# Moving the layernorm mean and variance arithmetic from the Vector engine to GpSimd, with its semaphores

A Trainium2 kernel in raw Bass, reviewed for correctness before it was run.

## The reference

~~~python
import numpy as np
import jax
import jax.numpy as jnp
def _softmax(x, axis=-1):
    return jax.nn.softmax(x, axis=axis)
def _gelu(x):
    return jax.nn.gelu(x, approximate=True)
def _silu(x):
    return jax.nn.silu(x)
def _sigmoid(x):
    return jax.nn.sigmoid(x)
def _layernorm(x, axis=-1, eps=1e-05):
    m = jnp.mean(x, axis=axis, keepdims=True)
    v = jnp.var(x, axis=axis, keepdims=True)
    return (x - m) / jnp.sqrt(v + eps)
def _scatter_add(tgt, idx, src, axis=0):
    return tgt.at[idx].add(src)
def _segment_sum(src, seg, n):
    return jax.ops.segment_sum(src, seg, n)
kernel_name = 'mk_adj_ffn_d1_adj_r2_c25afa'
def setup_inputs(seed: int=0):
    np.random.seed(seed)
    _w = jnp.asarray
    def _rec_inputs():
        import jax
        import jax.numpy as jnp
        _gk = jax.random.key(seed)
        x = 7.22e-05 + 1 * jax.random.normal(jax.random.fold_in(_gk, 1), (16, 512, 128), jnp.float32)
        _a = jax.random.bernoulli(jax.random.fold_in(_gk, 2), 0.00390625, (512, 512))
        _a = jnp.logical_or(_a, jnp.swapaxes(_a, -1, -2))
        _a = jnp.logical_or(_a, jnp.eye(512, dtype=bool))
        _af = _a.astype(jnp.float32)
        _af = _af * jax.random.uniform(jax.random.fold_in(_gk, 3), (512, 512), jnp.float32, 0.05, 0.000976562)
        adj = _af
        return (x, adj)
    x, adj = _rec_inputs()
    def _L0_gnn_setup():
        import jax, jax.numpy as jnp
        import numpy as np
        N_STEPS = 8
        SPATIAL_SCALE = 1.0
        key = jax.random.key(seed)
        ks = jax.random.split(key, 6)
        B, N, D = (32, 512, 128)
        x = jax.random.normal(ks[0], (B, N, D), dtype=jnp.float32)
        adj_mx = jax.random.uniform(ks[1], (N, N), dtype=jnp.float32) / N
        alpha_train = jnp.ones((N,), dtype=jnp.float32)
        w = jnp.eye(D, dtype=jnp.float32) + 0.01 * jax.random.normal(ks[2], (D, D), dtype=jnp.float32)
        d = jax.random.uniform(ks[3], (D,), dtype=jnp.float32)
        fc_in_w = jax.random.normal(ks[4], (D, D), dtype=jnp.float32) * (1.0 / np.sqrt(D))
        fc_in_b = jnp.zeros((D,), dtype=jnp.float32)
        return {'x': x, 'adj_mx': adj_mx, 'alpha_train': alpha_train, 'w': w, 'd': d, 'fc_in_w': fc_in_w, 'fc_in_b': fc_in_b, 'vt': 0}
    _L0_gnn_all = _L0_gnn_setup()
    _L0_gnn_in = {k: v for k, v in _L0_gnn_all.items() if k in ('alpha_train', 'w', 'd', 'fc_in_w', 'fc_in_b')}
    del _L0_gnn_all
    def _L0_ffn_setup():
        import jax, jax.numpy as jnp
        import numpy as np
        NUM_EXPERTS = 8
        TOP_K = 2
        B, S, D = (8, 4096, 128)
        def _moe(tokens, router_w, w1, b1, w2, b2):
            N = tokens.shape[0]
            E = router_w.shape[0]
            logits = tokens.astype(jnp.float32) @ router_w.astype(jnp.float32).T
            probs = jax.nn.softmax(logits, axis=-1)
            rw, re = jax.lax.top_k(probs, TOP_K)
            if TOP_K > 1:
                rw = rw / jnp.maximum(rw.sum(-1, keepdims=True), 1e-12)
            rw = rw.astype(tokens.dtype)
            combine = jnp.zeros((N, E), tokens.dtype).at[jnp.arange(N)[:, None], re].set(rw)
            out = tokens
            for e in range(E):
                h = jax.nn.gelu(tokens @ w1[e] + b1[e], approximate=False)
                y = h @ w2[e] + b2[e]
                out = out + combine[:, e:e + 1] * y
            return out
        key = jax.random.key(seed)
        ks = jax.random.split(key, 4)
        scale = 1.0 / np.sqrt(D).astype(np.float32)
        return {'input_embeddings': jax.random.normal(ks[0], (B, S, D), jnp.float32), 'router_w': jax.random.normal(ks[1], (NUM_EXPERTS, D), jnp.float32) * scale, 'w1': jax.random.normal(ks[2], (NUM_EXPERTS, D, D), jnp.float32) * scale, 'b1': jnp.zeros((NUM_EXPERTS, D), jnp.float32), 'w2': jax.random.normal(ks[3], (NUM_EXPERTS, D, D), jnp.float32) * scale, 'b2': jnp.zeros((NUM_EXPERTS, D), jnp.float32)}
    _L0_ffn_all = _L0_ffn_setup()
    _L0_ffn_in = {k: v for k, v in _L0_ffn_all.items() if k in ('router_w', 'w1', 'b1', 'w2', 'b2')}
    del _L0_ffn_all
    return {'x': x, 'adj': adj, 'L0_gnn_alpha_train': _L0_gnn_in['alpha_train'], 'L0_gnn_w': _L0_gnn_in['w'], 'L0_gnn_d': _L0_gnn_in['d'], 'L0_gnn_fc_in_w': _L0_gnn_in['fc_in_w'], 'L0_gnn_fc_in_b': _L0_gnn_in['fc_in_b'], 'L0_ffn_router_w': _L0_ffn_in['router_w'], 'L0_ffn_w1': _L0_ffn_in['w1'], 'L0_ffn_b1': _L0_ffn_in['b1'], 'L0_ffn_w2': _L0_ffn_in['w2'], 'L0_ffn_b2': _L0_ffn_in['b2']}
def reference(x, adj, L0_gnn_alpha_train, L0_gnn_w, L0_gnn_d, L0_gnn_fc_in_w, L0_gnn_fc_in_b, L0_ffn_router_w, L0_ffn_w1, L0_ffn_b1, L0_ffn_w2, L0_ffn_b2):
    import jax
    import jax.numpy as jnp
    def _L0_gnn_ref(x, adj_mx, alpha_train, w, d, fc_in_w, fc_in_b, vt):
        import jax, jax.numpy as jnp
        import numpy as np
        N_STEPS = 8
        SPATIAL_SCALE = 1.0
        x0 = jax.lax.stop_gradient(x)
        h = jnp.einsum('bnd,ed->bne', x, fc_in_w) + fc_in_b
        alph = jax.nn.sigmoid(alpha_train)[:, None]
        d_clamped = jnp.clip(d, 0.0, 1.0)
        w_eff = w * d_clamped @ w.T
        dt = jnp.float32(SPATIAL_SCALE / N_STEPS)
        def euler_step(h, _):
            ax = jnp.einsum('nm,bmd->bnd', adj_mx, h)
            f = alph * 0.5 * (ax - h) + h @ w_eff - h + x0
            return (h + dt * f, None)
        h, _ = jax.lax.scan(euler_step, h, None, length=N_STEPS)
        return h
    def _L0_ffn_ref(input_embeddings, router_w, w1, b1, w2, b2):
        import jax, jax.numpy as jnp
        import numpy as np
        NUM_EXPERTS = 8
        TOP_K = 2
        B, S, D = (8, 4096, 128)
        def _moe(tokens, router_w, w1, b1, w2, b2):
            N = tokens.shape[0]
            E = router_w.shape[0]
            logits = tokens.astype(jnp.float32) @ router_w.astype(jnp.float32).T
            probs = jax.nn.softmax(logits, axis=-1)
            rw, re = jax.lax.top_k(probs, TOP_K)
            if TOP_K > 1:
                rw = rw / jnp.maximum(rw.sum(-1, keepdims=True), 1e-12)
            rw = rw.astype(tokens.dtype)
            combine = jnp.zeros((N, E), tokens.dtype).at[jnp.arange(N)[:, None], re].set(rw)
            out = tokens
            for e in range(E):
                h = jax.nn.gelu(tokens @ w1[e] + b1[e], approximate=False)
                y = h @ w2[e] + b2[e]
                out = out + combine[:, e:e + 1] * y
            return out
        b, s, d = input_embeddings.shape
        tokens = input_embeddings.reshape(b * s, d)
        return _moe(tokens, router_w, w1, b1, w2, b2).reshape(b, s, d)
    x = x + _L0_gnn_ref(_layernorm(x, axis=-1), adj, L0_gnn_alpha_train, L0_gnn_w, L0_gnn_d, L0_gnn_fc_in_w, L0_gnn_fc_in_b, 0)
    x = x + _L0_ffn_ref(_layernorm(x, axis=-1), L0_ffn_router_w, L0_ffn_w1, L0_ffn_b1, L0_ffn_w2, L0_ffn_b2)
    return x
_drawn_inputs = setup_inputs
def setup_inputs(seed=0):
    import zlib
    import numpy as np
    out = dict(_drawn_inputs(seed))
    spreads = {'L0_gnn_alpha_train': (1.0, 0.6),
     'L0_gnn_fc_in_b': (0.0, 0.1),
     'L0_ffn_b1': (0.0, 0.446),
     'L0_ffn_b2': (0.0, 0.307)}
    factors = {'adj': 3.03}
    for name, (base, spread) in spreads.items():
        noise = np.random.default_rng([zlib.crc32(name.encode()), seed]).standard_normal(out[name].shape)
        drawn = base * np.exp(spread * noise) if base else spread * noise
        out[name] = jnp.asarray(drawn.astype(out[name].dtype))
    for name, factor in factors.items():
        out[name] = (out[name] * factor).astype(out[name].dtype)
    return out
~~~

## The kernel before

This version passed the check below.

Parts that the change does not touch are left out, as marked.

~~~python
import concourse.bass as bass
from concourse import mybir
from contextlib import ExitStack
from math import comb as binomial
FP32 = mybir.dt.float32
F32R = mybir.dt.float32r
I32 = mybir.dt.int32
ALU = mybir.AluOpType
ACT = mybir.ActivationFunctionType
AX = mybir.AxisListType
P = 128
STEPS = 8
DT = 1.0 / STEPS
EPS = 1e-5
BABY = 3
LAG = 5
RING = 6
def build(nc, x, adj, alpha, w, d, fc_w, fc_b, router_w, w1, b1, w2, b2, comb_rows, x0_rows, out):
    B, N, D = x.shape
    E = router_w.shape[0]
    NT = N // P
    GB = 2
    GROUPS = B // GB
    T = NT * GB
    ITEMS = GB * E
    W = GB * D
    C = 2 * E
    R = 32
    H = N // 2
    K = STEPS + 1
    assert D == P and K == BABY * BABY and N == 512
    ctx = ExitStack()
    with ctx:
        def sb(name, shape, dt=FP32):
            return ctx.enter_context(nc.sbuf_tensor(name, shape, dt))
        def sem(name):
            return ctx.enter_context(nc.semaphore(name))
# ... lines 38 to 43 left out
        LT = sb("LT", [P, BABY, 2, NT, N], F32R)
        M = sb("M", [P, 2, BABY, BABY, D], F32R)
# ... lines 46 to 61 left out
        GT = sb("GT", [P, GB, BABY, 2, N], F32R)
        y1s = GT[:, 1].rearrange("p i s n -> p (i s n)")[:, 0:2 * T * D] \
            .rearrange("p (s t b c) -> p s t b c", s=2, t=NT, b=GB)
        Q = sb("Q", [P, BABY, NT, GB, D])
# ... lines 66 to 69 left out
        SK = scr[:, 0]
        crep = scr[:, 1]
        z = scr[:, 0, 0:T, :].rearrange("p (t b) c -> p t b c", b=GB)
        res = scr[:, 1, 0:T, :].rearrange("p (t b) c -> p t b c", b=GB)
        bn = sb("bn", [P, 2, T, 6])
        mv = sb("mv", [P, 2, 3, T])
        ve = sb("ve", [P, 2, T])
        rstd = sb("rstd", [P, 2, T])
        shift = sb("shift", [P, T])
# ... lines 79 to 110 left out
        bank = [ctx.enter_context(nc.psum_tensor(f"bank{i}", [P, 512], FP32)) for i in range(8)]
# ... lines 112 to 118 left out
        set_own = sem("set_own")
        lnat_summed = sem("lnat_summed")
        lnat_ready, lnat_hi, lnat_lo = sem("lnat_ready"), sem("lnat_hi"), sem("lnat_lo")
        wt_ready, weff_mm = sem("wt_ready"), sem("weff_mm")
        pow_mm, pow_ready = sem("pow_mm"), sem("pow_ready")
        lt_mm, lt_hi, lt_lo = sem("lt_mm"), sem("lt_hi"), sem("lt_lo")
        fr_mm, crep_mm, crep_ready = sem("fr_mm"), sem("crep_mm"), sem("crep_ready")
        m_sum, m_hi, m_lo = sem("m_sum"), sem("m_hi"), sem("m_lo")
        ones_ready, v2_mm, v2_read = sem("ones_ready"), sem("v2_mm"), sem("v2_read")
        wsp_hi = sem("wsp_hi")
        small_ready, b2_zero = sem("small_ready"), sem("b2_zero")
        x_in = [sem(f"x_in{b}") for b in range(GB)]
        xg_copied = sem("xg_copied")
        ln_own = [sem("ln1_own"), sem("ln2_own")]
        ln_ve = [sem("ln1_ve"), sem("ln2_ve")]
        ln_rstd = [sem("ln1_rstd"), sem("ln2_rstd")]
        x0_ready = sem("x0_ready")
        x0_hi, x0_lo = sem("x0_hi"), sem("x0_lo")
        x0t_mm, x0t_hi, x0t_lo = sem("x0t_mm"), sem("x0t_hi"), sem("x0t_lo")
        x0_kept, x0q_in, x0_turned = sem("x0_kept"), sem("x0q_in"), sem("x0_turned")
        gt_mm, gt_hi, gt_lo = sem("gt_mm"), sem("gt_hi"), sem("gt_lo")
        q_mm, q_ready = sem("q_mm"), sem("q_ready")
        y2_hi, y2_lo = sem("y2_hi"), sem("y2_lo")
        y1_mm, y1_add = sem("y1_mm"), sem("y1_add")
        y1_hi, y1_lo = sem("y1_hi"), sem("y1_lo")
        xq_ready = sem("xq_ready")
        h8_mm, x1_add = sem("h8_mm"), sem("x1_add")
        z_ready, res_ready = sem("z_ready"), sem("res_ready")
        zt_mm, zt_hi, zt_lo = sem("zt_mm"), sem("zt_hi"), sem("zt_lo")
        zt_moved = sem("zt_moved")
        lg_mm, rt_own, rt_pre, rt_tanh, comb_ready = (sem(n) for n in ("lg_mm", "rt_own", "rt_pre", "rt_tanh", "comb_ready"))
        rep_mm = sem("rep_mm")
        ct_high = sem("ct_high")
        comb_stored = sem("comb_stored")
        rep_in = [sem(f"rep_in{k}") for k in range(5)]
        up_mm, gelu_done, sc_ready = sem("up_mm"), sem("gelu_done"), sem("sc_ready")
        sc_hi, down_mm = sem("sc_hi"), sem("down_mm")
        sc_lo = sem("sc_lo")
        yt_copied, ot_mm = sem("yt_copied"), sem("ot_mm")
        out_add = sem("out_add")
        out_stored = sem("out_stored")
        LN_OWN = T + 2
        RT_OWN = 17
        MASKED = -3.0e38
        GT_BANK = [2, 3, 0, 1]
        Y1_BANK = [2, 3, 0, 1]
        H8_BANK = [4, 5, 6, 7]
        REP_ITEMS = [0, 2, 6, 8, 14]
        REP_BANK, REP_PE = [3, 7], 6
        Z_SCALE, Z_ITEM = 4, 10
        UP_BANK, SUM_BANK = [4, 5, 6], [0, 1]
        X0_BANK, X0_SETUP = [0, 5], [6, 7]
        CREP_BANK, FR_BANK, V2_BANK = [1, 2, 3], [2, 0, 7], 2
        ZT_FIRST = [7, 6]
        ZT_BANK, OT_BANK, LG_BANK = [7, 3], [2, 6], 7
        x_v = x.rearrange("(g b) (t p) c -> g b p t c", b=GB, p=P)
        out_v = out.rearrange("(g b) (t p) c -> g b p t c", b=GB, p=P)
# ... lines 176 to 187 left out
        def _(sp):
# ... lines 189 to 231 left out
            def expert_weights(h, g=None, more=False):
# ... lines 233 to 238 left out
                if more:
                    keep_x0(g + 1)
                if g is not None:
                    sp.wait_ge(q_ready, T * g + T)
                else:
                    sp.wait_ge(sc_ready, ITEMS * h)
                sp.wait_ge(comb_stored, 64 * h + 64)
                if g is not None:
                    replicate(h, 0, 2, 0, 0)
                    if more:
# ... lines 249 to 251 left out
                replicate(h, 2, 2, 0, 6)
                if g is not None:
                    sp.wait_ge(h8_mm, NT * g + NT)
                replicate(h, 3, 6, 1, 0)
# ... lines 256 to 267 left out
                store(g - 1)
            expert_weights(GROUPS - 1)
            store(GROUPS - 1)
            sp.wait_ge(out_stored, 1 + 32 * GROUPS)
        @block.gpsimd
        def _(pool):
            nc.gpsimd.memset(ident[:, :], 0.0).then_inc(pool_own, 1)
            pool.wait_ge(pool_own, 1)
            nc.gpsimd.affine_select(out=ident[:, :], in_=ident[:, :], compare_op=ALU.not_equal, fill=1.0,
                                    base=0, pattern=[[-1, P]], channel_multiplier=1).then_inc(pool_const, 1)
            nc.gpsimd.iota(rank_i[:, :, :], pattern=[[0, T], [-1, E]], base=E, channel_multiplier=0)
            nc.gpsimd.memset(b2_raw, 0.0).then_inc(b2_zero, 1)
            nc.gpsimd.memset(nhalf[:, :], -0.5).then_inc(pool_own, 1)
            pool.wait_ge(pool_own, 2)
            nc.gpsimd.tensor_copy(rank[:, :, :], rank_i[:, :, :]).then_inc(pool_const, 1)
            def inverse_root(n, g):
                pool.wait_ge(ln_ve[n], g + 1)
                nc.gpsimd.tensor_tensor(rstd[:, n, :], ve[:, n, :], nhalf[:, :], ALU.pow).then_inc(ln_rstd[n], 1)
                if n == 0:
                    pool.wait_ge(ln_rstd[0], 2 * g + 1)
                    nc.gpsimd.tensor_tensor(shift[:, :], mv[:, 0, 0, :], rstd[:, 0, :], ALU.mult).then_inc(ln_rstd[0], 1)
            def residual(h):
                pool.wait_ge(z_ready, GB * h + GB)
                pool.wait_ge(out_add, 1 + GB * h)
                nc.gpsimd.tensor_tensor(res, x1, z, ALU.add).then_inc(res_ready, 1)
            inverse_root(0, 0)
            def iteration(g, first=False, final=False):
                if not first:
                    residual(g - 1)
                if not final:
                    inverse_root(0, g + 1)
                inverse_root(1, g)
            iteration(0, first=True)
            with pool.Fori(1, GROUPS - 1) as g:
                iteration(g)
            iteration(GROUPS - 1, final=True)
            residual(GROUPS - 1)
        @block.scalar
        def _(act):
# ... lines 307 to 310 left out
            def scale_x0(g):
                act.wait_ge(ln_rstd[0], 2 * g + 2)
                for t in range(T):
                    last = nc.scalar.activation(x0[:, t // GB, t % GB, :], xn[:, t // GB, t % GB, :], ACT.Identity,
# ... lines 315 to 320 left out
            def copy_x(g):
                act.wait_ge(x0_ready, g + 1)
                if not (isinstance(g, int) and g == 0):
                    act.wait_ge(xq_ready, g)
                high(xg[:, :, :, :], xn[:, :, :, :]).then_inc(xg_copied, 1)
# ... lines 326 to 391 left out
            def experts(h, g=None, more=False):
                for i in range(ITEMS):
# ... lines 394 to 397 left out
                    nc.scalar.activation(hid[:, i % 2, :], bank[UP_BANK[i % 3]][:, :], ACT.Gelu,
                                         bias=cols[:, B1_COL + e:B1_COL + e + 1]).then_inc(gelu_done, 1)
                    if i == 1 and g is None:
                        copy_comb(h)
                    if i >= 1:
                        item_high(h, i - 1)
                    if i == Z_ITEM + 1 and g is not None:
                        high_z(g, 0)
                    if i == ITEMS - 4:
                        copy_sum(h, 0)
                    if i == Z_ITEM + 2 and g is not None:
                        high_z(g, 1)
                item_high(h, ITEMS - 1)
                if more:
                    high_turned(g + 1)
                copy_sum(h, 1)
                if g is not None and not more:
                    route_tanh(g)
            def iteration(g, first=False, final=False):
                if not first:
                    move_zt(g - 1)
                    high_gt(g, 3, 3)
                for p in range(2):
                    act.wait_ge(q_ready, T * g + NT * (p + 1))
                    high(y2s[:, 0, 2 * p:2 * p + 2], Q[:, 2, 2 * p:2 * p + 2]).then_inc(y2_hi, 1)
                    if p == 0 and not first:
                        copy_comb(g - 1)
                    if p == 0 and not final:
                        scale_x0(g + 1)
                        high_x0(g + 1)
                for t in range(NT):
                    act.wait_ge(y1_add, NT * g + t + 1)
                    high(y1s[:, 0, t], y1[:, t]).then_inc(y1_hi, 1)
                if not final:
                    copy_x(g + 1)
                if first:
# ... lines 434 to 440 left out
                else:
                    experts(g - 1, g, not final)
                    if not final:
                        high_gt(g + 1, 0, 0)
                        route_tanh(g)
                        for k in range(1, 3):
                            high_gt(g + 1, k, k)
            iteration(0, first=True)
            with act.Fori(1, GROUPS - 1) as g:
                iteration(g)
            iteration(GROUPS - 1, final=True)
            move_zt(GROUPS - 1)
            experts(GROUPS - 1)
        @block.vector
        def _(dve):
            v = nc.vector
            def low(dst, src, hi):
                return v.tensor_tensor(dst, src, hi.bitcast(FP32), ALU.subtract)
            def ln_stats(n, g, src, t):
                v.bn_stats(bn[:, n, t, :], src[:, t // GB, t % GB, :]).then_inc(ln_own[n], 1)
            def ln_var(n, g):
                mean_e, mean_o = bn[:, n, :, 1], bn[:, n, :, 4]
                if n == 0 and not (isinstance(g, int) and g == 0):
                    dve.wait_ge(ln_rstd[0], 2 * g)
                dve.wait_ge(ln_own[n], LN_OWN * g + T)
                v.tensor_tensor(mv[:, n, 1, :], mean_e, mean_o, ALU.subtract)
                v.tensor_tensor(mv[:, n, 2, :], bn[:, n, :, 2], bn[:, n, :, 5], ALU.add)
                v.tensor_tensor(mv[:, n, 0, :], mean_e, mean_o, ALU.add).then_inc(ln_own[n], 1)
                dve.wait_ge(ln_own[n], LN_OWN * g + T + 1)
                v.tensor_tensor(mv[:, n, 1, :], mv[:, n, 1, :], mv[:, n, 1, :], ALU.mult)
                v.tensor_scalar(mv[:, n, 0, :], mv[:, n, 0, :], -0.5, None, ALU.mult)
                v.tensor_scalar(mv[:, n, 2, :], mv[:, n, 2, :], 1.0 / D, EPS, ALU.mult, ALU.add).then_inc(ln_own[n], 1)
                dve.wait_ge(ln_own[n], LN_OWN * g + T + 2)
                v.scalar_tensor_tensor(out=ve[:, n, :], in0=mv[:, n, 1, :], scalar=0.25, in1=mv[:, n, 2, :],
                                       op0=ALU.mult, op1=ALU.add).then_inc(ln_ve[n], 1)
            def norm_x_stats(g, b):
                dve.wait_ge(x_in[b], 16 * g + 16)
                for t in range(NT):
                    ln_stats(0, g, xn, t * GB + b)
            def normalise(n, dst, src, t):
                return v.tensor_scalar(dst[:, t // GB, t % GB, :], src[:, t // GB, t % GB, :],
                                       mv[:, n, 0, t:t + 1], rstd[:, n, t:t + 1], ALU.add, ALU.mult)
            def scale_first_x0():
                dve.wait_ge(ln_rstd[0], 1)
                for t in range(T):
                    last = normalise(0, x0, xn, t)
                last.then_inc(x0_ready, 1)
            def scale_z(g, b, half):
                if b == 0 and half == 0:
                    dve.wait_ge(ln_rstd[1], g + 1)
                for t in (2 * half, 2 * half + 1):
                    last = normalise(1, z, x1, GB * t + b)
                if half == 1:
# ... lines 494 to 527 left out
            dve.wait_ge(sig_exp, 1)
            step(v.tensor_scalar(node[:, 1, :], node[:, 0, :], 1.0, None, ALU.add))
            step(v.reciprocal(node[:, 2, :], node[:, 1, :]))
            v.tensor_scalar(node[:, 3, :], node[:, 2, :], DT * 0.5, None, ALU.mult).then_inc(node_ready, 1)
            step(v.tensor_scalar(node[:, 0, :], node[:, 2, :], -DT * 0.5, 1.0 - DT, ALU.mult, ALU.add))
            dve.wait_ge(pool_const, 1)
            def diagonal(t):
                dve.wait_ge(adj_scaled, t + 1)
                diag = Lnat[:, t, t * P:(t + 1) * P]
                v.scalar_tensor_tensor(out=diag, in0=ident[:, :], scalar=node[:, 0, t:t + 1],
                                       in1=diag, op0=ALU.mult, op1=ALU.add).then_inc(lnat_ready, 1)
            def low_natural(t):
                dve.wait_ge(lnat_hi, t + 1)
                low(Lns[:, 1, t], Lnat[:, t, :], Lns[:, 0, t]).then_inc(lnat_lo, 1)
            for t in range(NT):
                diagonal(t)
                if t >= 1:
                    low_natural(t - 1)
            low_natural(NT - 1)
            low_lt(0)
            dve.wait_ge(rows_t, 2)
            dve.wait_ge(w_t, 1)
            v.tensor_copy(cols[:, NT:], bank[1][:, 2 * P:2 * P + E + 2 + E]).then_inc(cols_ready, 1)
            dve.wait_ge(cols_ready, 2)
            step(v.tensor_scalar(dclip[:, :], cols[:, D_COL:D_COL + 1], 0.0, 1.0, ALU.max, ALU.min))
            v.tensor_copy(wT[:, 0, :], bank[1][:, 0:P])
            v.tensor_scalar(wT[:, 1, :], bank[1][:, 0:P], dclip[:, :], None, ALU.mult).then_inc(wt_ready, 1)
            for b in range(GB):
                norm_x_stats(0, b)
            ln_var(0, 0)
            dve.wait_ge(weff_mm, 1)
            v.tensor_scalar(Rp[:, 0, :], bank[1][:, P:2 * P], DT, None, ALU.mult).then_inc(pow_ready, 1)
            low_lt(1, [0])
            v.tensor_scalar(ident_dt, ident[:, :], DT, None, ALU.mult)
            v.tensor_scalar(ones[:, :], ident[:, :], 0.0, 1.0, ALU.mult, ALU.add).then_inc(ones_ready, 1)
            scale_first_x0()
            power_out(1, 2, 1, bank[3])
            low_lt(1, [1])
            for t in range(2):
                v.tensor_reduce(node[:, 4, t:t + 1], Lnat[:, t, :], AX.X, ALU.add)
            power_out(2, 3, 2, bank[3])
            for b in range(GB):
                low_x0(0, b)
            low_lt(1, [2])
            for t in range(2, NT):
                last = v.tensor_reduce(node[:, 4, t:t + 1], Lnat[:, t, :], AX.X, ALU.add)
            last.then_inc(lnat_summed, 1)
            power_out(3, 5, 4, bank[1])
            def sum_powers(i):
                for k in range(STEPS - i):
                    last = v.scalar_tensor_tensor(out=SK[:, k, :], in0=Rp[:, i - 1, :], scalar=DT * binomial(k + i, i),
                                                  in1=ident_dt if i == 1 else SK[:, k, :],
                                                  op0=ALU.mult, op1=ALU.add)
                step(last)
            def evacuate_crep(c):
                dve.wait_ge(crep_mm, c + 1)
                for r in range(BABY):
                    k = STEPS - (BABY * c + r)
                    last = v.tensor_scalar(crep[:, k, :], bank[CREP_BANK[c]][:, r * D:(r + 1) * D],
                                           float(binomial(STEPS, k)), None, ALU.mult)
                last.then_inc(crep_ready, 1)
            dve.wait_ge(pow_ready, 4)
# ... lines 590 to 600 left out
            both = ident[:, 0:2 * R].rearrange("p (k r) -> p k r", r=R)
            v.tensor_tensor(pick[:, :, :], both[:, :, 0:E], both[:, :, E:2 * E], ALU.add)
            v.tensor_reduce(quarters[:, :, :], ident[:, :].rearrange("p (b h r) -> p b h r", b=GB, r=R), AX.X, ALU.add)
            first = P - R
            v.tensor_scalar(rts[:, 0:first], ident[:, 0:first], 0.0, None, ALU.mult)
            v.tensor_scalar(rts[:, first + C:], ident[:, C:], 0.0, None, ALU.mult)
            step(v.tensor_copy(rts[:, first:first + E], cols[:, RT_COL:RT_COL + E]))
            low(rts[:, first + E:first + C], cols[:, RT_COL:RT_COL + E], rts[:, first:first + E])
            for c in range(BABY):
                dve.wait_ge(fr_mm, c + 1)
                for r in range(BABY):
                    k = STEPS - (BABY * c + r)
                    src = bank[FR_BANK[c]][:, r * D:(r + 1) * D]
                    if k == STEPS:
                        last = v.tensor_copy(SK[:, k, :], src)
                    else:
                        last = v.scalar_tensor_tensor(out=SK[:, k, :], in0=src, scalar=float(binomial(STEPS, k)),
                                                      in1=ident_dt if k == STEPS - 1 else SK[:, k, :],
                                                      op0=ALU.mult, op1=ALU.add)
                last.then_inc(m_sum, 1)
                if c == 0:
                    low_lt(2, [0])
                else:
                    low_gt(0, 2 * c - 1, 1 + c)
            for b in range(GB):
                norm_x_stats(1, b)
            ln_var(0, 1)
            dve.wait_ge(m_hi, 1)
            low(M[:, 1], SK.rearrange("p (j i) c -> p j i c", i=BABY), M[:, 0]).then_inc(m_lo, 1)
            low_lt(2, [1])
            def bias_term(i):
                cj = crep.rearrange("p (j i) c -> p j i c", i=BABY)
                for t in range(NT):
                    last = v.scalar_tensor_tensor(out=bias[:, t], in0=cj[:, :, i, :], scalar=node[:, 3 + i, t:t + 1],
                                                  in1=cj[:, :, 0, :] if i == 1 else bias[:, t],
                                                  op0=ALU.mult, op1=ALU.add)
                step(last)
            dve.wait_ge(crep_ready, BABY)
            dve.wait_ge(lnat_summed, 1)
            bias_term(1)
            dve.wait_ge(v2_mm, 1)
            v.tensor_tensor(v2_diag, bank[V2_BANK][:, :].rearrange("p (t c) -> p t c", c=P),
                            ident[:, :].unsqueeze(1).to_broadcast([P, NT, P]), ALU.mult).then_inc(v2_read, 1)
            dve.wait_ge(v2_read, 1)
            step(v.tensor_reduce(node[:, 5, :], v2_diag, AX.X, ALU.add))
            low_lt(2, [2])
            bias_term(2)
# ... lines 648 to 651 left out
            def split_b2():
                dve.wait_ge(b2_in, 16 * 3 * (P // R))
                step(v.tensor_copy(b2_high.bitcast(F32R), b2_raw[:, 1]))
                step(v.tensor_tensor(b2_high, b2_raw[:, 1], b2_high, ALU.subtract))
                step(v.tensor_copy(b2_top.bitcast(F32R), b2_raw[:, 0]))
                step(v.tensor_tensor(b2_top, b2_top, b2_high, ALU.add))
                for b in range(GB):
                    for half in range(2):
                        last = v.tensor_scalar(b2s[:, b, half, :], b2_top, quarters[:, b, half:half + 1], None, ALU.mult)
                last.then_inc(small_ready, 1)
            def per_token(k):
# ... lines 663 to 668 left out
            def route_start(h):
                dve.wait_ge(lg_mm, h + 1)
                routed(h, 1, v.transpose(lgT[:, :, :].rearrange("p t r -> p (t r)"), bank[LG_BANK][:, 0:H]))
                lg = lgT[:, :, 0:C].rearrange("p t (s e) -> p t e s", s=2)
                routed(h, 2, v.tensor_reduce(rt[:, 2], lg, AX.X, ALU.add))
                routed(h, 3, v.tensor_reduce(rm[:, 0, :], rt[:, 2], AX.X, ALU.max))
                routed(h, 4, v.tensor_tensor(rt[:, 0], rt[:, 2], per_token(0), ALU.subtract))
            def route_on(h, part):
                if part == 0:
                    routed(h, 5, v.scalar_tensor_tensor(out=rt[:, 5], in0=rt[:, 0], scalar=0.0, in1=rank[:, :, :],
                                                        op0=ALU.is_equal, op1=ALU.mult))
                    routed(h, 6, v.tensor_reduce(rm[:, 1, :], rt[:, 5], AX.X, ALU.max))
                    routed(h, 7, v.tensor_tensor(rt[:, 3], rt[:, 5], per_token(1), ALU.is_equal))
                    routed(h, 8, v.scalar_tensor_tensor(out=rt[:, 1], in0=rt[:, 3], scalar=MASKED, in1=rt[:, 0],
                                                        op0=ALU.mult, op1=ALU.add))
                    v.tensor_reduce(rm[:, 3, :], rt[:, 1], AX.X, ALU.max).then_inc(rt_pre, 1)
                elif part == 1:
                    dve.wait_ge(rt_pre, h + 1)
                    routed(h, 9, v.tensor_tensor(rt[:, 2], rt[:, 1], per_token(3), ALU.subtract))
                    routed(h, 10, v.scalar_tensor_tensor(out=rt[:, 5], in0=rt[:, 2], scalar=0.0, in1=rank[:, :, :],
                                                        op0=ALU.is_equal, op1=ALU.mult))
                    routed(h, 11, v.tensor_reduce(rm[:, 2, :], rt[:, 5], AX.X, ALU.max))
                    v.tensor_tensor(rt[:, 4], rt[:, 5], per_token(2), ALU.is_equal).then_inc(rt_own, 1)
                elif part == 2:
                    dve.wait_ge(rt_tanh, h + 1)
                    v.tensor_scalar(rm[:, 5, :], rm[:, 4, :], -0.5, 0.5, ALU.mult, ALU.add)
                    routed(h, 13, v.tensor_scalar(rm[:, 6, :], rm[:, 4, :], 0.5, 0.5, ALU.mult, ALU.add))
                    v.tensor_tensor(rt[:, 0], rt[:, 3], per_token(5), ALU.mult)
                    routed(h, 14, v.tensor_tensor(rt[:, 5], rt[:, 4], per_token(6), ALU.mult))
                else:
                    routed(h, 15, v.tensor_tensor(cc[:, :, 3, :], rt[:, 0], rt[:, 5], ALU.add))
                    routed(h, 16, v.tensor_copy(cc[:, :, 0:4:2, :].bitcast(F32R), twice(cc[:, :, 3, :])))
                    routed(h, 17, v.tensor_tensor(cc[:, :, 1, :], cc[:, :, 3, :], cc[:, :, 0, :], ALU.subtract))
                    if not (isinstance(h, int) and h == 0):
                        dve.wait_ge(comb_stored, 64 * h)
                        dve.wait_ge(ct_high, h)
# ... lines 705 to 708 left out
            def add_out(h, b):
# ... lines 710 to 712 left out
                v.tensor_tensor(outs[:, b, :, :], bank[OT_BANK[b]][:, :].rearrange("p (t c) -> p t c", c=D),
                                res[:, :, b, :], ALU.add).then_inc(out_add, 1)
            def scale_item(h, i, by_pe):
                dve.wait_ge(gelu_done, ITEMS * h + i + 1)
                if by_pe:
                    dve.wait_ge(rep_mm, i + 1)
                elif i in REP_ITEMS:
                    dve.wait_ge(rep_in[REP_ITEMS.index(i)], 16 * h + 16)
                if i >= 3:
                    wait_low(dve, h, i - 3)
                v.tensor_tensor(scaled[:, i % 3, :], hid[:, i % 2, :], bank[REP_BANK[i % 2]][:, :] if by_pe else rep(i),
                                ALU.mult).then_inc(sc_ready, 1)
            def item_low(h, i):
                dve.wait_ge(sc_hi, ITEMS * h + i + 1)
                low(scs[:, i % RING, 1, :], scaled[:, i % 3, :], scs[:, i % RING, 0, :]).then_inc(sc_lo, 1)
            def experts(h, g=None, more=False):
                for i in range(ITEMS):
                    scale_item(h, i, g is None and i < REP_PE)
                    if i >= 1:
                        item_low(h, i - 1)
                    if i == 1 and g is not None:
                        ln_var(1, g)
                    if Z_SCALE <= i < Z_SCALE + 4 and g is not None:
                        scale_z(g, (i - Z_SCALE) // 2, (i - Z_SCALE) % 2)
                    if i in (Z_ITEM + 1, Z_ITEM + 2) and g is not None:
                        low_z(g, i - Z_ITEM - 1)
                item_low(h, ITEMS - 1)
                add_out(h, 0)
                if g is not None:
                    route_start(g)
                if more:
                    for b in range(GB):
                        low_turned(g + 1, b)
                    route_on(g, 0)
                    low_gt(g + 1, 0, 0)
                elif g is not None:
                    for part in range(4):
                        route_on(g, part)
# ... lines 751 to 755 left out
            def iteration(g, first=False, final=False):
                if not first and not final:
                    for b in range(GB):
                        norm_x_stats(g + 1, b)
                if not first:
                    low_gt(g, 3, 3)
                def low_y2(p):
                    dve.wait_ge(y2_hi, 2 * g + p + 1)
                    low(y2s[:, 1, 2 * p:2 * p + 2], Q[:, 2, 2 * p:2 * p + 2],
                        y2s[:, 0, 2 * p:2 * p + 2]).then_inc(y2_lo, 1)
                if not first:
                    dve.wait_ge(res_ready, g)
                for i in range(T):
                    b, t = q_tile(i)
                    dve.wait_ge(q_mm, T * g + i + 1)
                    src = bank[GT_BANK[i % 4]][:, 0:BABY * D].rearrange("p (j c) -> p j c", c=D)
                    v.tensor_tensor(Q[:, :, t, b, :], src, bias[:, t], ALU.add).then_inc(q_ready, 1)
                    if not first and i < 2:
                        route_on(g - 1, 2 + i)
                    if first and i in (1, 3):
                        low_weights(i // 2)
                    if not first and not final and i == 2:
                        ln_var(0, g + 1)
                    if i == T - 3:
                        low_y2(0)
                    if not final and i == T - 2:
                        low_x0(g + 1, 0)
                low_y2(1)
                if not final:
                    low_x0(g + 1, 1)
                def low_y1(t):
                    dve.wait_ge(y1_hi, NT * g + t + 1)
                    low(y1s[:, 1, t], y1[:, t], y1s[:, 0, t]).then_inc(y1_lo, 1)
                for t in range(NT):
                    dve.wait_ge(y1_mm, NT * g + t + 1)
                    if t == 0:
                        dve.wait_ge(y2_lo, 2 * g + 2)
                    v.tensor_tensor(y1[:, t], bank[Y1_BANK[t]][:, 0:W].rearrange("p (b c) -> p b c", c=D),
                                    Q[:, 1, t], ALU.add).then_inc(y1_add, 1)
                    if t >= 1:
                        low_y1(t - 1)
                low_y1(NT - 1)
                dve.wait_ge(xg_copied, g + 1)
                dve.wait_ge(q_ready, T * g + T)
                v.tensor_tensor(Q[:, 0], Q[:, 0], xg[:, :, :, :], ALU.add).then_inc(xq_ready, 1)
                if not first and not final:
                    for b in range(GB):
                        turn_x0(g + 1, b)
                def x1_stats(t):
                    dve.wait_ge(x1_add, NT * g + t + 1)
                    for b in range(GB):
                        ln_stats(1, g, x1, GB * t + b)
                dve.wait_ge(xq_ready, g + 1)
                for t in range(NT):
                    dve.wait_ge(h8_mm, NT * g + t + 1)
                    v.tensor_tensor(x1[:, t], bank[H8_BANK[t]][:, 0:W].rearrange("p (b c) -> p b c", c=D),
                                    Q[:, 0, t], ALU.add).then_inc(x1_add, 1)
                    if t >= 1:
                        x1_stats(t - 1)
                x1_stats(NT - 1)
                if first:
                    ln_var(1, g)
                    for b in range(GB):
                        low_x0t(g + 1, b)
                    split_b2()
                    for b in range(GB):
                        for half in range(2):
                            scale_z(g, b, half)
                    for k in range(2):
                        low_gt(g + 1, k, k)
                    for b in range(GB):
                        low_z(g, b, ZT_FIRST)
                    low_gt(g + 1, 2, 2)
                    route_start(g)
                    route_on(g, 0)
                    route_on(g, 1)
                else:
                    experts(g - 1, g, not final)
            iteration(0, first=True)
            with dve.Fori(1, GROUPS - 1) as g:
                iteration(g)
            iteration(GROUPS - 1, final=True)
            experts(GROUPS - 1)
        @block.tensor
        def _(pe):
# ... lines 841 to 864 left out
            def power_tile(k, a):
                for t in range(NT):
                    if k == 1 and a == 0:
                        pe.wait_ge(lt_lo, t + 1)
                    c = slice(a * P, (a + 1) * P)
# ... lines 870 to 925 left out
            for m in range(NT):
                for k in range(2):
                    last = pe.matmul(bank[V2_BANK][:, :], ones[:, :], LT[:, 1, k, m, :],
                                     start=(m == 0 and k == 0), stop=(m == NT - 1 and k == 1))
            last.then_inc(v2_mm, 1)
            power_tile(2, 2)
# ... lines 932 to 971 left out
            def experts(h, g=None, more=False):
                for s in range(ITEMS + LAG):
                    if s < ITEMS:
                        b, e = s // E, s % E
                        if s >= 3:
                            pe.wait_ge(gelu_done, ITEMS * h + s - 2)
                        elif g is not None:
                            pe.wait_ge(x1_add, NT * g + s + 1)
                        elif UP_BANK[s] in OT_BANK:
# ... lines 981 to 983 left out
                        mm3(bank[UP_BANK[s % 3]][:, :], w1s[:, 0, e, :], w1s[:, 1, e, :],
                            zT[:, 0, b, :], zT[:, 1, b, :], True, True).then_inc(up_mm, 1)
                        if s == 1 and g is None:
                            pe.wait_ge(ct_high, h + 1)
                            replicate(h, 0)
                        if 1 <= s < REP_PE and g is None:
                            replicate(h, s)
                    i = s - LAG
                    if i >= 0:
# ... lines 993 to 996 left out
                        if e == 0:
                            for half in range(2):
                                pe.matmul(bank[SUM_BANK[b]][:, half * H:(half + 1) * H], b2s[:, b, half, :], combT[:, :],
                                          start=False, stop=False)
                    if s in (Z_ITEM, Z_ITEM + 1) and g is not None:
                        transpose_z(g, s - Z_ITEM)
                    if s == ITEMS - 1:
# ... lines 1004 to 1011 left out
                if more:
                    nodes_product(1)
                    nodes_product(2)
            def iteration(g, first=False, final=False):
                if not first:
                    nodes_product(3)
# ... lines 1018 to 1064 left out
_INS = ['x', 'adj', 'L0_gnn_alpha_train', 'L0_gnn_w', 'L0_gnn_d', 'L0_gnn_fc_in_w', 'L0_gnn_fc_in_b',
        'L0_ffn_router_w', 'L0_ffn_w1', 'L0_ffn_b1', 'L0_ffn_w2', 'L0_ffn_b2']
def kernel(**inputs):
# ... lines 1068 to 1073 left out
    for name in _INS:
        a = _np.ascontiguousarray(inputs[name])
        arrays[f"in_{name}_dram"] = a
        args.append(nc.dram_tensor(f"in_{name}_dram", a.shape, _mybir.dt.from_np(a.dtype), kind="ExternalInput").ap())
    shape = arrays["in_x_dram"].shape
    E, (B, N) = inputs["L0_ffn_router_w"].shape[0], shape[0:2]
    args.append(nc.dram_tensor("comb_rows", (B // 2, 2, E, N), _mybir.dt.float32, kind="Internal").ap())
    args.append(nc.dram_tensor("x0_rows", (2, N, shape[2]), _mybir.dt.float32, kind="Internal").ap())
    args.append(nc.dram_tensor("out_0_dram", shape, _mybir.dt.float32, kind="ExternalOutput").ap())
# ... lines 1083 to 1086 left out
~~~

## The change

The Vector engine keeps only the `bn_stats` calls. The small per-token arithmetic that turns them into a negated mean and a variance plus epsilon moves to GpSimd, directly in front of the inverse root that already runs there. `ln_own` now counts only the statistics, a new `ln_sums` pair orders the GpSimd steps, and the Vector engine waits on `ln_rstd` before it overwrites the statistics of the previous group. The aim is to take a chain of short dependent instructions off the busy Vector queue.

~~~diff
--- before.py
+++ after.py
@@ -130,8 +130,9 @@
         x_in = [sem(f"x_in{b}") for b in range(GB)]
         xg_copied = sem("xg_copied")
         ln_own = [sem("ln1_own"), sem("ln2_own")]
         ln_ve = [sem("ln1_ve"), sem("ln2_ve")]
+        ln_sums = [sem("ln1_sums"), sem("ln2_sums")]
         ln_rstd = [sem("ln1_rstd"), sem("ln2_rstd")]
         x0_ready = sem("x0_ready")
         x0_hi, x0_lo = sem("x0_hi"), sem("x0_lo")
         x0t_mm, x0t_hi, x0t_lo = sem("x0t_mm"), sem("x0t_hi"), sem("x0t_lo")
@@ -156,9 +157,8 @@
         sc_lo = sem("sc_lo")
         yt_copied, ot_mm = sem("yt_copied"), sem("ot_mm")
         out_add = sem("out_add")
         out_stored = sem("out_stored")
-        LN_OWN = T + 2
         RT_OWN = 17
         MASKED = -3.0e38
         GT_BANK = [2, 3, 0, 1]
         Y1_BANK = [2, 3, 0, 1]
@@ -279,9 +279,24 @@
             nc.gpsimd.memset(b2_raw, 0.0).then_inc(b2_zero, 1)
             nc.gpsimd.memset(nhalf[:, :], -0.5).then_inc(pool_own, 1)
             pool.wait_ge(pool_own, 2)
             nc.gpsimd.tensor_copy(rank[:, :, :], rank_i[:, :, :]).then_inc(pool_const, 1)
+            def variance(n, g):
+                mean_e, mean_o = bn[:, n, :, 1], bn[:, n, :, 4]
+                pool.wait_ge(ln_own[n], T * g + T)
+                nc.gpsimd.tensor_tensor(mv[:, n, 1, :], mean_e, mean_o, ALU.subtract)
+                nc.gpsimd.tensor_tensor(mv[:, n, 2, :], bn[:, n, :, 2], bn[:, n, :, 5], ALU.add)
+                nc.gpsimd.tensor_tensor(mv[:, n, 0, :], mean_e, mean_o, ALU.add).then_inc(ln_sums[n], 1)
+                pool.wait_ge(ln_sums[n], 3 * g + 1)
+                nc.gpsimd.tensor_scalar(mv[:, n, 0, :], mv[:, n, 0, :], -0.5, None, ALU.mult)
+                nc.gpsimd.tensor_scalar(mv[:, n, 2, :], mv[:, n, 2, :], 1.0 / D, EPS, ALU.mult, ALU.add)
+                nc.gpsimd.tensor_scalar(ve[:, n, :], mv[:, n, 1, :], 0.25, None, ALU.mult).then_inc(ln_sums[n], 1)
+                pool.wait_ge(ln_sums[n], 3 * g + 2)
+                nc.gpsimd.tensor_tensor(mv[:, n, 1, :], mv[:, n, 1, :], ve[:, n, :], ALU.mult).then_inc(ln_sums[n], 1)
+                pool.wait_ge(ln_sums[n], 3 * g + 3)
+                nc.gpsimd.tensor_tensor(ve[:, n, :], mv[:, n, 1, :], mv[:, n, 2, :], ALU.add).then_inc(ln_ve[n], 1)
             def inverse_root(n, g):
+                variance(n, g)
                 pool.wait_ge(ln_ve[n], g + 1)
                 nc.gpsimd.tensor_tensor(rstd[:, n, :], ve[:, n, :], nhalf[:, :], ALU.pow).then_inc(ln_rstd[n], 1)
                 if n == 0:
                     pool.wait_ge(ln_rstd[0], 2 * g + 1)
@@ -457,25 +472,12 @@
             def low(dst, src, hi):
                 return v.tensor_tensor(dst, src, hi.bitcast(FP32), ALU.subtract)
             def ln_stats(n, g, src, t):
                 v.bn_stats(bn[:, n, t, :], src[:, t // GB, t % GB, :]).then_inc(ln_own[n], 1)
-            def ln_var(n, g):
-                mean_e, mean_o = bn[:, n, :, 1], bn[:, n, :, 4]
-                if n == 0 and not (isinstance(g, int) and g == 0):
-                    dve.wait_ge(ln_rstd[0], 2 * g)
-                dve.wait_ge(ln_own[n], LN_OWN * g + T)
-                v.tensor_tensor(mv[:, n, 1, :], mean_e, mean_o, ALU.subtract)
-                v.tensor_tensor(mv[:, n, 2, :], bn[:, n, :, 2], bn[:, n, :, 5], ALU.add)
-                v.tensor_tensor(mv[:, n, 0, :], mean_e, mean_o, ALU.add).then_inc(ln_own[n], 1)
-                dve.wait_ge(ln_own[n], LN_OWN * g + T + 1)
-                v.tensor_tensor(mv[:, n, 1, :], mv[:, n, 1, :], mv[:, n, 1, :], ALU.mult)
-                v.tensor_scalar(mv[:, n, 0, :], mv[:, n, 0, :], -0.5, None, ALU.mult)
-                v.tensor_scalar(mv[:, n, 2, :], mv[:, n, 2, :], 1.0 / D, EPS, ALU.mult, ALU.add).then_inc(ln_own[n], 1)
-                dve.wait_ge(ln_own[n], LN_OWN * g + T + 2)
-                v.scalar_tensor_tensor(out=ve[:, n, :], in0=mv[:, n, 1, :], scalar=0.25, in1=mv[:, n, 2, :],
-                                       op0=ALU.mult, op1=ALU.add).then_inc(ln_ve[n], 1)
             def norm_x_stats(g, b):
                 dve.wait_ge(x_in[b], 16 * g + 16)
+                if not (isinstance(g, int) and g == 0):
+                    dve.wait_ge(ln_rstd[0], 2 * g)
                 for t in range(NT):
                     ln_stats(0, g, xn, t * GB + b)
             def normalise(n, dst, src, t):
                 return v.tensor_scalar(dst[:, t // GB, t % GB, :], src[:, t // GB, t % GB, :],
@@ -553,9 +555,8 @@
             v.tensor_copy(wT[:, 0, :], bank[1][:, 0:P])
             v.tensor_scalar(wT[:, 1, :], bank[1][:, 0:P], dclip[:, :], None, ALU.mult).then_inc(wt_ready, 1)
             for b in range(GB):
                 norm_x_stats(0, b)
-            ln_var(0, 0)
             dve.wait_ge(weff_mm, 1)
             v.tensor_scalar(Rp[:, 0, :], bank[1][:, P:2 * P], DT, None, ALU.mult).then_inc(pow_ready, 1)
             low_lt(1, [0])
             v.tensor_scalar(ident_dt, ident[:, :], DT, None, ALU.mult)
@@ -623,9 +624,8 @@
                 else:
                     low_gt(0, 2 * c - 1, 1 + c)
             for b in range(GB):
                 norm_x_stats(1, b)
-            ln_var(0, 1)
             dve.wait_ge(m_hi, 1)
             low(M[:, 1], SK.rearrange("p (j i) c -> p j i c", i=BABY), M[:, 0]).then_inc(m_lo, 1)
             low_lt(2, [1])
             def bias_term(i):
@@ -729,10 +729,8 @@
                 for i in range(ITEMS):
                     scale_item(h, i, g is None and i < REP_PE)
                     if i >= 1:
                         item_low(h, i - 1)
-                    if i == 1 and g is not None:
-                        ln_var(1, g)
                     if Z_SCALE <= i < Z_SCALE + 4 and g is not None:
                         scale_z(g, (i - Z_SCALE) // 2, (i - Z_SCALE) % 2)
                     if i in (Z_ITEM + 1, Z_ITEM + 2) and g is not None:
                         low_z(g, i - Z_ITEM - 1)
@@ -773,10 +771,8 @@
                     if not first and i < 2:
                         route_on(g - 1, 2 + i)
                     if first and i in (1, 3):
                         low_weights(i // 2)
-                    if not first and not final and i == 2:
-                        ln_var(0, g + 1)
                     if i == T - 3:
                         low_y2(0)
                     if not final and i == T - 2:
                         low_x0(g + 1, 0)
@@ -805,17 +801,18 @@
                     dve.wait_ge(x1_add, NT * g + t + 1)
                     for b in range(GB):
                         ln_stats(1, g, x1, GB * t + b)
                 dve.wait_ge(xq_ready, g + 1)
+                if not first:
+                    dve.wait_ge(ln_rstd[1], g)
                 for t in range(NT):
                     dve.wait_ge(h8_mm, NT * g + t + 1)
                     v.tensor_tensor(x1[:, t], bank[H8_BANK[t]][:, 0:W].rearrange("p (b c) -> p b c", c=D),
                                     Q[:, 0, t], ALU.add).then_inc(x1_add, 1)
                     if t >= 1:
                         x1_stats(t - 1)
                 x1_stats(NT - 1)
                 if first:
-                    ln_var(1, g)
                     for b in range(GB):
                         low_x0t(g + 1, b)
                     split_b2()
                     for b in range(GB):
~~~

## The check

The check is the build for the chip, then a run in the instruction-level simulator with its race detector on. The run must end, and the outputs must be finite and agree with the reference within bounds. The ways it can end:

A. it passes
B. a data race: two accesses to the same memory (SBUF, PSUM or DRAM) that nothing orders, a PSUM bank conflict among them
C. a semaphore race: a wait that different increments can meet, or an increment or clear that is not ordered with a wait and can change what the wait sees
D. deadlock or hang: instructions wait on each other for ever, whether the build finds the cycle, the simulator stops, or the run times out
E. NaN or inf turns up in an output or on the way
F. wrong values: finite, but they differ from the reference by more than the check allows
G. a read of memory that was never written or still holds another tile's data, or an access out of bounds
H. the build refuses the kernel: no space, an operand or instruction that the hardware rules do not allow, or a check of the builder such as low-precision accumulation
I. the chip stops the program with an error

## The review, before the run

Sizes used: B=16, GB=2, GROUPS=8, NT=4, T=8.

**Call coverage.** The removed `ln_var` calls were (0,0), (0,1), (1,0), (0,g+1) for g=1..6, and (1,g) for g=1..7. `inverse_root` on Pool runs for exactly those pairs and now calls `variance` first. Both `ln_ve` and `ln_rstd` keep their old counts.

**Counts.**
- `ln_own[n]` gains only T=8 per group, from `ln_stats`. Pool waits for `T * g + T`, and the last value is 64.
- `ln_sums[n]` gains three per group: after the sums, after `ve = 0.25*mv1`, and after the product. The waits are 3g+1, 3g+2 and 3g+3, all on Pool.
- `ln_own` cannot run ahead of Pool. The next group's statistics wait for `ln_rstd[0]` at 2g, or `ln_rstd[1]` at g.

**bn, written by Vector and now read by Pool.** This is the new cross-engine buffer.
- For n=0, `norm_x_stats(g)` waits `dve.wait_ge(ln_rstd[0], 2 * g)`. That value comes from the shift multiply of group g-1, after Pool's reads of bn. The setup call for g=1 passes the `isinstance` test and waits for 2.
- For n=1, `dve.wait_ge(ln_rstd[1], g)` stands before the x1 additions and statistics. Group 0 needs no such wait.

**mv and ve, now written by Pool.**
- `mv[:, 0, 0]` is read by Pool's own `shift` multiply, and Pool does not wait for that multiply's increment itself. The order goes through Vector: shift raises `ln_rstd[0]` to 2g+2, `norm_x_stats(g+1)` waits for it, its statistics raise `ln_own[0]`, and Pool waits for that.
- `scale_first_x0` also reads `mv[:, 0, 0]`. It precedes `norm_x_stats(1, b)` in Vector order, so Pool's group 1 writes follow it.
- `mv[:, 1, 0]` is read by `scale_z(g)`, which precedes group g+1's `x1_stats` on Vector. Pool's next write waits for those increments.
- `ve` is read by the power, and its next write also follows `ln_rstd`.

**rstd and shift, read by ScalarE in `scale_x0(g+1)`.** `high_x0(g+1)` follows it, and Vector's `low_x0(g+1, ...)` consumes that result in iteration g. The next `norm_x_stats` is in iteration g+1, so Pool's rewrite stays behind the read.

**Order inside `variance`.** Each dependent stage waits for the increment of the last instruction before it. The first three operations share one increment on the third, so earlier Pool instructions must have finished by then. The passing version already used this when `rank_i` from `iota` was read after the later `nhalf` memset's increment. Operands stay in the same partitions, so no Q7 core reads another core's output.

**Deadlock.**
- In iteration g Pool runs `residual(g-1)`, then `inverse_root(0, g+1)`, then `inverse_root(1, g)`.
- Vector starts iteration g wanting `ln_rstd[0]` at 2g+2, which Pool reaches in iteration g-1 before needing x1 statistics of g-1.
- The statistics of g+1 come before `dve.wait_ge(res_ready, g)`, and Pool's residual does not need those statistics.
- `ln_rstd[1]` at g was already required by `scale_z(g-1)`.
- The final iteration skips the x statistics on both sides. No cycle was found.

**Lost waits.** Nothing visible on Vector relied on the removed `ln_own` self-waits. `x1_stats` waits on `x1_add`, `low(M[:, 1], ...)` waits on `m_hi`, and the routing parts carry their own waits.

**Numerics.** `mv1 * (0.25 * mv1) + (mv2 / D + EPS)` is the old formula. `mv0` is still minus the mean.

**Hardware rules.** All operands are fp32 in SBUF, so GpSimd's lack of a PSUM port does not matter. The fused `scalar_tensor_tensor` was split into plain operations. `tensor_tensor` on GpSimd was already in use. Two extra semaphores on roughly a hundred stay below the 256 that the Trainium skill's "Trainium Kernel Development and Optimization" gives per core, of which some are reserved.

**Least trusted place.** `nc.gpsimd.tensor_scalar` with immediates and a `None` second scalar has no earlier use on this engine in the visible code. The second doubt is whether an omitted line still names `LN_OWN` or `ln_own`; no visible line names `LN_OWN`.

Chances: A 90%, B 3%, C 1%, D 2%, E 0.5%, F 1%, G 0.5%, H 1.5%, I 0.5%.

Forecast: A.

## The result

The version passed the check.

## An earlier try

An earlier version of this change failed with a data race:

~~~text
RaceCondition: Single-core race (core 0)
READ(mv) without proper synchronization with prior op WRITE(mv) which is Pool instruction #15, but this READ is only synchronized with Pool instructions through #14.
Prior Instruction I-278 :  PL TensorTensor wait:S[ln1_sums]>=1 out=[dt.float32@mv_set+8:[[48, 128], [1, 8]]] in=[dt.float32@mv_set+8:[[48, 128], [1, 8]], dt.float32@mv_set+8:[[48, 128], [1, 8]]] op=AluOpType.mult 
Current Instruction I-281 :  PL TensorScalarPtr out=[dt.float32@mv_set+8:[[48, 128], [1, 8]]] in=[dt.float32@mv_set+8:[[48, 128], [1, 8]], 0.25] op0=AluOpType.mult reverse0=False op1=AluOpType.bypass reverse1=False apply_transpose=False is_tensor_scalar_addr=False is_scalar_tensor_tensor=False is_tensor_tensor_scan=False negate_second_output=False  update:S[ln1_sums]++1
~~~

From that version to this one:

~~~diff
--- before.py
+++ after.py
@@ -280,24 +280,25 @@
             nc.gpsimd.memset(nhalf[:, :], -0.5).then_inc(pool_own, 1)
             pool.wait_ge(pool_own, 2)
             nc.gpsimd.tensor_copy(rank[:, :, :], rank_i[:, :, :]).then_inc(pool_const, 1)
             def variance(n, g):
                 mean_e, mean_o = bn[:, n, :, 1], bn[:, n, :, 4]
                 pool.wait_ge(ln_own[n], T * g + T)
                 nc.gpsimd.tensor_tensor(mv[:, n, 1, :], mean_e, mean_o, ALU.subtract)
                 nc.gpsimd.tensor_tensor(mv[:, n, 2, :], bn[:, n, :, 2], bn[:, n, :, 5], ALU.add)
                 nc.gpsimd.tensor_tensor(mv[:, n, 0, :], mean_e, mean_o, ALU.add).then_inc(ln_sums[n], 1)
-                pool.wait_ge(ln_sums[n], 2 * g + 1)
-                nc.gpsimd.tensor_tensor(mv[:, n, 1, :], mv[:, n, 1, :], mv[:, n, 1, :], ALU.mult)
+                pool.wait_ge(ln_sums[n], 3 * g + 1)
                 nc.gpsimd.tensor_scalar(mv[:, n, 0, :], mv[:, n, 0, :], -0.5, None, ALU.mult)
                 nc.gpsimd.tensor_scalar(mv[:, n, 2, :], mv[:, n, 2, :], 1.0 / D, EPS, ALU.mult, ALU.add)
-                nc.gpsimd.tensor_scalar(mv[:, n, 1, :], mv[:, n, 1, :], 0.25, None, ALU.mult).then_inc(ln_sums[n], 1)
-                pool.wait_ge(ln_sums[n], 2 * g + 2)
+                nc.gpsimd.tensor_scalar(ve[:, n, :], mv[:, n, 1, :], 0.25, None, ALU.mult).then_inc(ln_sums[n], 1)
+                pool.wait_ge(ln_sums[n], 3 * g + 2)
+                nc.gpsimd.tensor_tensor(mv[:, n, 1, :], mv[:, n, 1, :], ve[:, n, :], ALU.mult).then_inc(ln_sums[n], 1)
+                pool.wait_ge(ln_sums[n], 3 * g + 3)
                 nc.gpsimd.tensor_tensor(ve[:, n, :], mv[:, n, 1, :], mv[:, n, 2, :], ALU.add).then_inc(ln_ve[n], 1)
             def inverse_root(n, g):
                 variance(n, g)
                 pool.wait_ge(ln_ve[n], g + 1)
                 nc.gpsimd.tensor_tensor(rstd[:, n, :], ve[:, n, :], nhalf[:, :], ALU.pow).then_inc(ln_rstd[n], 1)
                 if n == 0:
                     pool.wait_ge(ln_rstd[0], 2 * g + 1)
                     nc.gpsimd.tensor_tensor(shift[:, :], mv[:, 0, 0, :], rstd[:, 0, :], ALU.mult).then_inc(ln_rstd[0], 1)
             def residual(h):
~~~

## Which parts matter

Each of these was run through the same check:

- the change without its part at lines 160 to 284 (from `LN_OWN = T + 2`) of the kernel before: deadlocked ("DeadlockException: Deadlock detected! / simulate(): machine quiescent with 69 timeline(s) still parked — deadlock: /   core 0 I-1997: parked on DeviceAcquire { device: Engine { engine: PE, component: WAIT_STAGE }, role: OTHER, parts: DeviceParts { mask: 65535, mode: 0 } }")

## Why

**The arithmetic inside `variance`.** This is the riskiest place, and the earlier try decides it. That version squared the mean difference into `mv[:, n, 1, :]`. It then scaled the same slice by 0.25 three Pool instructions later (I-278 to I-281), with no wait in between.

The detector reported "READ(mv) without proper synchronization with prior op WRITE(mv)". Both instructions were on Pool and on the same 128 partitions. Queue order and matching partitions therefore did not count as order.

The passing version removes that pair:
- After `pool.wait_ge(ln_sums[n], 3 * g + 1)` the three operations are independent. One rewrites `mv0`, one rewrites `mv2`, and one reads `mv1` into `ve`.
- The product reads `mv1` and `ve`. It stands behind `pool.wait_ge(ln_sums[n], 3 * g + 2)`.
- The last add reads that product. It stands behind `pool.wait_ge(ln_sums[n], 3 * g + 3)`.

There are three increments per group and the waits are 3g+1, 3g+2 and 3g+3, so the counts agree on every trip. Keeping the old 2g+k waits with three increments would have let the waits pass too early from the second group on (not run).

**One increment for three instructions.** Only the third opening operation raises `ln_sums`. In the earlier try the square read `mv1`, which the first of those three had written, after that single wait. The report names the later read instead, and says it was "only synchronized with Pool instructions through #14". An increment on the last instruction therefore covers the earlier ones for this detector.

**`bn`, written by Vector and now read by Pool.** Vector must not overwrite the statistics while Pool still reads them. For n=0, `dve.wait_ge(ln_rstd[0], 2 * g)` in `norm_x_stats` reaches its value only after the previous group's shift multiply. The setup call for group 1 waits for 2.

For n=1, `dve.wait_ge(ln_rstd[1], g)` guards the x1 statistics. The same count was already met in Vector's previous iteration, where `scale_z(g-1)` waits for `ln_rstd[1]` at g. The new wait should therefore already be met when Vector reaches it. Whether the check needs either new wait was not run.

**`mv`, `ve` and `rstd` across groups.** Pool's next `variance` waits for `ln_own[n]` at `T * g + T`. Those statistics follow the Vector waits above, so they follow Pool's power and shift multiply of the previous group. `scale_first_x0` and `scale_z` read `mv` and `rstd` on Vector ahead of those statistics. The ScalarE reader `scale_x0` is tied in through `high_x0` and `low_x0`, whose bodies are among the lines left out.

**A removed producer needs its replacement.** In the run without lines 160 to 284, `ln_var` was gone from Vector and nothing on Pool replaced it. In Pool's code order `pool.wait_ge(ln_ve[n], g + 1)` stands before the power that raises `ln_rstd`. Pool stopped at that wait, because no instruction raised `ln_ve`.

In Vector's code order, `scale_first_x0` waits for `ln_rstd[0]` at 1, so Vector waits for Pool. The message prints a parked PE timeline out of 69. The path through Pool is read from the code, not from the message.

**Numerics.** `mv1 * (0.25 * mv1) + (mv2 / D + EPS)` is the old formula, and a factor of 0.25 is a power of two. The outputs agreed within the bounds.

**Not settled.** No run removes the new Vector waits one at a time, and no run reports timing.

## On a chip

The skill's "GPSIMD Engine Reference" says that consecutive Pool instructions are no barrier between the Q7 cores and that completion needs all eight. The stale read it describes is of partitions that another core wrote, so the `ln_sums` waits, on the same partitions, go beyond the case it names. The simulator pass does not show the gain: the skill's "SBUF — State Buffer" says that a GpSimd instruction reading SBUF contends with a Vector instruction that has two SBUF inputs, and Vector runs many of those. The pass shows that the build and the simulator accept GpSimd `tensor_scalar` with immediates; no run on a chip is shown.

## The review in hindsight

The forecast was right. The deciding step was "Each dependent stage waits for the increment of the last instruction before it", checked against the waits 3g+1, 3g+2 and 3g+3. That is exactly the place where the earlier try lacked a wait.

The review also followed the write-after-read path from `shift` through `ln_rstd`, Vector's statistics and `ln_own` back to Pool. That path closes Pool's reuse of `mv` and `ve` for n=0; the same path, from the power's increment of `ln_rstd[1]`, does so for n=1.

One supporting remark is true but does not settle the order by itself: "Operands stay in the same partitions, so no Q7 core reads another core's output." The earlier try raced with the same partitions on both sides, so that remark could not have excused a missing wait in this check. The conclusion did not depend on it, since the waits were cited first.

The least trusted place was `nc.gpsimd.tensor_scalar`, while the run history puts the danger in the ordering of Pool's own instructions.

## What to carry to other kernels

When a chain of small operations moves to another engine, mark every value that one instruction writes and a later one on that engine reads, and put a semaphore wait between each such pair; queue order alone was reported as a race here. Check also that no buffer is overwritten before its earlier readers, on any engine, are done. Splitting a fused instruction adds a new pair of this kind, so count the stages again and renumber the per-trip waits. When the producer of a semaphore is removed from one engine, add its replacement in the same change, because a half-moved chain can leave a wait that nothing can meet.
